# A change to a kernel

A Trainium2 kernel in raw Bass. Each change is traced through the code before it is run; then its result is given, and at the end why.

## The inputs

The reference program's inputs, by name, type and shape:

~~~text
x: float32 [4, 256, 256]
ctx_512: float32 [4, 256, 64]
g_xattn: float32 [1]
g_ffn: float32 [1]
L0_xattn_W0: float32 [8, 64, 32]
L0_xattn_a_self0: float32 [8, 32]
L0_xattn_a_neigh0: float32 [8, 32]
L0_xattn_b0: float32 [8, 32]
L0_xattn_W1: float32 [8, 256, 32]
L0_xattn_a_self1: float32 [8, 32]
L0_xattn_a_neigh1: float32 [8, 32]
L0_xattn_b1: float32 [8, 32]
L0_ffn_w_router: float32 [8, 256]
L0_ffn_wg: float32 [8, 640, 256]
L0_ffn_wu: float32 [8, 640, 256]
L0_ffn_wd: float32 [8, 256, 640]
L0_ffn_sg: float32 [2, 640, 256]
L0_ffn_su: float32 [2, 640, 256]
L0_ffn_sd: float32 [2, 256, 640]
~~~

## The kernel

This version passes the check below. Parts that the changes do not touch are left out, as marked.

~~~python
# ... lines 1 to 3 stand in the diff
F32 = mybir.dt.float32
BF16 = mybir.dt.bfloat16
U32 = mybir.dt.uint32
I32 = mybir.dt.int32
ALU = mybir.AluOpType
ACT = mybir.ActivationFunctionType
AX = mybir.AxisListType
P = 128
B, N, D = 4, 256, 256
F_IN = 64
HEADS, FO = 8, 32
E, NSH, I = 8, 2, 640
T = B * N
HV = N // P
TT = T // P
KC = D // P
IC = I // P
TOPK = 2
SLOT_TILES = TOPK * TT + E - 1
REGION = T + P
REGIONS = E + 1
ROW = D + 8
W_COL, ID_COL = D, D + 1
QUAD = 4
UNITS = HV * HEADS // QUAD
# ... lines 29 to 33 left out
GU = 2 * I
W_EXP = KC * GU + IC * D
GATE_CHUNKS = ((0, 256), (256, 256), (512, 128))
# ... lines 37 to 43 stand in the diff
PEELED = 4
ROUTED_LOOPS = (SLOT_TILES - 1 - PEELED) // SLOTS_IN
N_PARAMS = 2 * LAYERS * D + 2
QUADS = HEADS // QUAD
ORDER = ((0, 0), (1, 0), (2, 0), (0, 1), (3, 0), (1, 1), (2, 1), (3, 1))
STREAM = len(ORDER)
ALL_UNITS = STREAM * UNITS
LAST = STREAM - 1
PAIR = 2
# ... lines 53 to 67 left out
def filler_slots(w):
    if w < FIRST_FILL:
        return ()
    if w < SECOND_FILL:
        first = 2 * (w - FIRST_FILL) - 1
        return tuple((0, s) if 0 <= s < PIECES + len(DOWNS) else None for s in (first, first + 1))
# ... lines 74 to 79 stand in the diff
def build(nc, x, ctx_t, w0, w1, params, bias_t, w_router, w_experts, slots, out):
    with ExitStack() as stack:
        def sb(name, shape, dt=F32):
            return stack.enter_context(nc.sbuf_tensor(name, shape, dt))[(slice(None),) * len(shape)]
        def bank(name, shape, dt=F32):
            return stack.enter_context(nc.psum_tensor(name, shape, dt))[(slice(None),) * len(shape)]
# ... lines 86 to 92 stand in the diff
        router_w = sb("router_w", [P, KC, E])
        tanh_gates = sb("tanh_gates", [P, 2])
        hidden = sb("hidden", [P, NSH * IC * N])
        hid_shared = hidden.rearrange("p (e i n) -> p e i n", e=NSH, i=IC)
        hid = hidden[:, 0:2 * I].rearrange("p (s i) -> p s i", s=2)
        hid_t = hidden[:, 2 * I:4 * I].rearrange("p (s i n) -> p s i n", s=2, i=IC)
        gate_tanh = sb("gate_tanh", [P, 3, N])
        gate_silu = sb("gate_silu", [P, 3, N])
        y_sb = sb("y_sb", [P, HV, D])
        tile_in = sb("tile_in", [P, SLOTS_IN, ROW])
# ... lines 103 to 107 left out
        def carve(shape, dt=F32):
            n = 1
            for s in shape[1:]:
                n *= s
            n = n if dt == F32 else (n + 1) // 2
            a = scratch_at[0]
            scratch_at[0] = a + n
            assert scratch_at[0] <= E * W_EXP
            v = weights[:, a:a + n]
            if dt != F32:
                v = v.bitcast(dt)
            if len(shape) == 3:
                v = v.rearrange("p (a b) -> p a b", a=shape[1])
            return v
        x_in = [carve([P, HV, D]) if n < PAIR else sb(f"x_in{n}", [P, HV, D]) for n in range(B)]
# ... lines 123 to 133 left out
        rest = carve([P, N])
        logits = carve([P, AHEAD, QUAD * N])
        probs_t = carve([P, 2, QUAD * HV * P])
        neg_max = carve([P, AHEAD, QUAD])
        sums = carve([P, PAIR, HV * HEADS])
        o_inv = carve([P, HV * HEADS])
        invb = carve([P, QUADS, N])
        bias = carve([P, 3, LAYERS * QUADS])
        stats = [carve([P, HV, 8]) for c in range(PAIR)]
        att = carve([P, QUADS, N])
        inv_wide = att.rearrange("p a (h f) -> p (a h) f", f=FO)
# ... lines 145 to 150 stand in the diff
        def bias_col(kind, layer, quad):
            a = layer * QUADS + quad
            return bias[:, kind, a:a + 1]
        ps_z = bank("ps_z", [P, 2, 512])
        ps_pt = bank("ps_pt", [P, QUAD * HV * P])
        ps_y = ps_pt.rearrange("p (h c d) -> p h c d", h=HV, c=PAIR)
        ps_f = bank("ps_f", [P, 512])
        ps_t = bank("ps_t", [P, 512])
        ps_o = bank("ps_o", [P, 512])
        ps_gu = bank("ps_gu", [P, 512])
        ps_chunk = (ps_gu, ps_z[:, 0, :], ps_z[:, 1, :])
        ld_w0, ld_w1, ld_router = sem("ld_w0"), sem("ld_w1"), sem("ld_router")
        ld_params0, ld_params = sem("ld_params0"), sem("ld_params")
        ld_x = [sem(f"ld_x{n}") for n in range(B)]
        ld_ctx = [sem(f"ld_ctx{c}") for c in range(PAIR)]
        ld_shared = sem("ld_shared")
        ld_expert = [sem(f"ld_expert{e}") for e in range(E)]
        const_step, ident_ready = sem("const_step"), sem("ident_ready")
        pick8_ready, pick_ready, ramp_ready = sem("pick8_ready"), sem("pick_ready"), sem("ramp_ready")
        gates_ready, prod_ready, wa_step, wa_ready = sem("gates_ready"), sem("prod_ready"), sem("wa_step"), sem("wa_ready")
        dstep, bn_ready, var_ready, inv_ready, mask_ready = sem("dstep"), sem("bn_ready"), sem("var_ready"), sem("inv_ready"), sem("mask_ready")
        mask_step = sem("mask_step")
        pool_passed = sem("pool_passed")
        node_scores, feat_ready, feat_copied, parts_ready = sem("node_scores"), sem("feat_ready"), sem("feat_copied"), sem("parts_ready")
        z_ready, z_copied, bent_ready, max_ready = sem("z_ready"), sem("z_copied"), sem("bent_ready"), sem("max_ready")
        probs_ready, probs_turned = sem("probs_ready"), sem("probs_turned")
        probs_copied = sem("probs_copied")
        o_ready, o_read, exp_ready = sem("o_ready"), sem("o_read"), sem("exp_ready")
        sums_inverted, invb_turned, invb_copied = sem("sums_inverted"), sem("invb_turned"), sem("invb_copied")
        h0_ready, h1_ready, h1_turned, h1_read = sem("h0_ready"), sem("h1_ready"), sem("h1_turned"), sem("h1_read")
        ld_bias, bias_ready = sem("ld_bias"), sem("bias_ready")
# ... lines 182 to 188 stand in the diff
        r_gu, r_tanh, r_silu, r_hid = sem("r_gu"), sem("r_tanh"), sem("r_silu"), sem("r_hid")
        r_ht, r_htc, r_y, r_ysb = sem("r_ht"), sem("r_htc"), sem("r_y"), sem("r_ysb")
        r_ld = [sem(f"r_ld{i}") for i in range(SLOTS_IN)]
        r_xt, r_xtc, r_add = sem("r_xt"), sem("r_xtc"), sem("r_add")
        w_exp = weights.rearrange("p (e w) -> p e w", e=E + NSH)
        router_exp = sb("router_exp", [P, HV, E])
        score_r = sb("score_r", [P, HV, E])
        sel = sb("sel", [P, TOPK, HV * E])
        both_bf = sb("both_bf", [P, HV * E], BF16)
        tmp_r = sb("tmp_r", [P, HV * E])
        best = sb("best", [P, TOPK, HV])
        top_r = sb("top_r", [P, HV])
# ... lines 201 to 207 stand in the diff
        cmp_r = sb("cmp_r", [P, SLOT_TILES * E])
        start_r = sb("start_r", [P, SLOT_TILES])
        expert_f = sb("expert_f", [P, SLOT_TILES])
        expert_i = sb("expert_i", [P, SLOT_TILES], I32)
        row_i = sb("row_i", [P, SLOT_TILES], I32)
        ramp_pri = sb("ramp_pri", [P, E])
        ramp_region = sb("ramp_region", [P, E])
        ramp_128 = sb("ramp_128", [P, TT])
        ramp_tile = sb("ramp_tile", [P, SLOT_TILES])
# ... lines 217 to 224 left out
        def _(sp):
            def load_ctx(n):
                sp.dma_start(ctx_sb[n % PAIR][0:F_IN, :], ctx_t[n]).then_inc(ld_ctx[n % PAIR], 16)
            def load_x(n):
                sp.dma_start(x_in[n], x[n * N:(n + 1) * N, :].rearrange("(h p) d -> p h d", p=P)).then_inc(ld_x[n], 16)
# ... lines 230 to 237 left out
            sp.dma_start(w1_sb, w1.rearrange("(k p) n -> p k n", p=P)).then_inc(ld_w1, 16)
            sp.dma_start(bias[:, 0, :], bias_t).then_inc(ld_bias, 16)
            sp.dma_start(router_w, w_router.rearrange("(k p) e -> p k e", p=P)).then_inc(ld_router, 16)
            for n in range(PAIR, B):
                load_x(n)
            for n in range(PAIR, B):
                sp.wait_ge(feat_ready, n - PAIR + 1)
                load_ctx(n)
            sp.dma_start(w_exp[:, E:E + NSH, :], w_experts[E:E + NSH].rearrange("e p w -> p e w")).then_inc(ld_shared, 16)
            sp.wait_ge(fill_step, 3)
            fill = pad_row.rearrange("p (o r) -> p o r", o=1).to_broadcast([P, REGION // P, ROW])
            for e in range(REGIONS):
                sp.dma_start(slots[e * REGION:(e + 1) * REGION, :].rearrange("(k p) r -> p k r", p=P), fill).then_inc(st_fill, 16)
            sp.dma_start(out[T:T + P, :], zero_row).then_inc(st_fill, 16)
            for e in range(E - LATE):
# ... lines 253 to 261 stand in the diff
                sp.dma_start(tile_in[:, slot, :], slots[bass.ds(row, P), :]).then_inc(r_ld[slot], 16)
            for j in range(SLOTS_IN):
                load_tile(j, j)
            FULL = SLOT_TILES // SLOTS_IN - 1
            with sp.Fori(1, 1 + FULL) as q:
                for s in range(SLOTS_IN):
                    j = SLOTS_IN * q + s
                    sp.wait_ge(r_add, 16 * (j - SLOTS_IN + 1))
                    load_tile(j, s)
            for j in range(SLOTS_IN * (1 + FULL), SLOT_TILES):
                sp.wait_ge(r_add, 16 * (j - SLOTS_IN + 1))
                load_tile(j, j % SLOTS_IN)
            sp.wait_ge(r_add, 16 * SLOT_TILES)
        @block.gpsimd
        def _(pool):
# ... lines 277 to 291 left out
            pool.memset(ones_bf, 1.0).then_inc(ramp_ready, 1)
            pool.memset(below, 1.0).then_inc(const_step, 1)
            pool.wait_ge(const_step, 5)
            pool.affine_select(out=below, in_=below, compare_op=ALU.is_gt, fill=0.0, base=0,
                               pattern=[[1, P]], channel_multiplier=-1).then_inc(ramp_ready, 1)
            for ramp, step, first, mult in ((ramp_pri, -1, E, 0), (ramp_128, P, 0, 0), (ramp_tile, 1, 0, 0),
                                            (ramp_region, REGION, 0, 0), (next_row, REGION, 0, 0), (token_id, P, 0, 1)):
                pool.iota(ramp, pattern=[[step, ramp.shape[1]]], base=first, channel_multiplier=mult,
                          allow_small_or_imprecise_dtypes=True).then_inc(ramp_ready, 1)
            pool.memset(zero_row, 0.0).then_inc(fill_step, 1)
            pool.memset(pad_row, 0.0).then_inc(fill_step, 1)
# ... lines 303 to 327 stand in the diff
                    pool.tensor_scalar(mask[n][:, half, :], x_in[n][:, half, :], stats[c][:, half, 6:7], stats[c][:, half, 7:8],
                                       ALU.subtract, ALU.mult).then_inc(mask_step, 1)
                pool.wait_ge(mask_step, HV * (n + 1))
                pool.tensor_scalar(mask[n], mask[n], 1.0, MASK, ALU.subtract, ALU.mult).then_inc(mask_ready, 1)
            for n in range(B):
# ... lines 333 to 339 left out
                                           w1_sb[:, k, :].rearrange("p (s h f) -> p s h f", s=1, h=HEADS).to_broadcast([P, SIDES, HEADS, FO]),
                                           a_of[:, 1], ALU.mult).then_inc(prod_ready, 1)
# ... lines 342 to 354 stand in the diff
                pool.sem_inc(pool_passed, 1)
                pool.indirect_dma_start(
                    out=out, out_offset=bass.IndirectOffsetOnAxis(ap=tile_in[:, slot, ID_COL:ID_COL + 1].bitcast(U32), axis=0),
                    in_=y_sb[:, y_slot, :], in_offset=None, compute_op=ALU.add).then_inc(r_add, 16)
                pool.wait_ge(r_add, 16 * (j + 1))
            with pool.Fori(0, SLOT_TILES // SLOTS_IN) as q:
                for s in range(SLOTS_IN):
                    add_tile(SLOTS_IN * q + s, s, s % 2)
            for j in range(SLOT_TILES - SLOT_TILES % SLOTS_IN, SLOT_TILES):
                add_tile(j, j % SLOTS_IN, j % 2)
        @block.tensor
        def _(pe):
# ... lines 367 to 402 left out
            def scores(w):
                L, u = w // UNITS, w % UNITS
                half, quad = u // 2, u % 2
                v = parts_t[L % PAIR]
                if u == 0:
                    pe.wait_ge(parts_ready, L + 1)
                if w > 0:
                    pe.wait_ge(z_copied, w)
                for pair in range(QUAD // 2):
                    h = quad * QUAD + 2 * pair
                    pe.matmul(ps_z[:, pair, :], v[0:PART_ROWS, half * P:(half + 1) * P],
                              pick_self[0:PART_ROWS, h:h + 2, :], start=True, stop=False, skip_group_check=True)
                    for i in range(2):
                        mm = pe.matmul(ps_z[:, pair, i * N:(i + 1) * N], pick_neigh[0:PART_ROWS, h + i, :],
                                       v[0:PART_ROWS, :], start=False, stop=True, skip_group_check=True)
                mm.then_inc(z_ready, 1)
# ... lines 419 to 425 left out
            def weigh(w):
                L, u = w // UNITS, w % UNITS
                half, quad = u // 2, u % 2
# ... lines 429 to 442 left out
            def turn_rows(src, done):
                for half in range(HV):
                    for k in range(KC):
                        mm = pe.transpose(ps_t[:, (k * HV + half) * P:(k * HV + half + 1) * P],
                                          src[:, half, k * P:(k + 1) * P], ident)
                mm.then_inc(done, 1)
            def spread_inverse(L):
# ... lines 450 to 453 left out
                for quad in range(QUADS):
                    for half in range(HV):
                        a = half * HEADS + quad * QUAD
                        v = inv_wide[:, a:a + QUAD, :].rearrange("p h f -> p (h f)")
                        mm = pe.transpose(ps_f[:, quad * N + half * P:quad * N + (half + 1) * P], v, ident)
                mm.then_inc(invb_turned, 1)
            def turn_h1(L):
                n = ORDER[L][0]
                pe.wait_ge(h1_ready, n + 1)
                for half in range(HV):
                    for quad in range(QUADS):
                        mm = pe.transpose(ps_t[:, half * D + quad * P:half * D + (quad + 1) * P],
                                          elu[L % PAIR][:, quad, half * P:(half + 1) * P], ident)
# ... lines 467 to 473 stand in the diff
                    for k in range(KC):
                        mm = pe.matmul(dst[:, half * E:(half + 1) * E], x_norm_t[n % PAIR][:, k, half * P:(half + 1) * P],
                                       router_w[:, k, :], start=(k == 0), stop=(k == KC - 1))
                mm.then_inc(router_ready, 1)
            def ranks(n, dst):
                pe.wait_ge(both_ready, n + 1)
                first, second = both_bf[:, 0:E], both_bf[:, E:2 * E]
                pe.matmul(dst[:, 0:E], below, first, start=True, stop=True)
                pe.matmul(dst[:, E:2 * E], below, second, start=True, stop=False)
                pe.matmul(dst[:, E:2 * E], ones_bf, first, start=False, stop=True)
                pe.matmul(dst[:, 2 * E:3 * E], ones_bf, first, start=True, stop=False)
                pe.matmul(dst[:, 2 * E:3 * E], ones_bf, second, start=False, stop=True).then_inc(ranks_ready, 1)
            def gate_up(n, i, dst):
                base = (E + i // IC) * W_EXP
                for part, col in enumerate(gate_col(i % IC)):
                    for k in range(KC):
                        a = base + k * GU + col
                        mm = pe.matmul(dst[:, part * N:(part + 1) * N], weights[:, a:a + P],
                                       x_norm_t[n % PAIR][:, k, :], start=(k == 0), stop=(k == KC - 1))
                mm.then_inc(gu_ready, 1)
            def down(n, half, e, dst):
                for i in range(IC):
                    a = (E + e) * W_EXP + KC * GU + i * D
                    mm = pe.matmul(dst, hid_shared[:, e, i, half * P:(half + 1) * P], weights[:, a:a + D],
# ... lines 498 to 510 stand in the diff
                    gate_up(n, piece, ps_gu)
                else:
                    half, e = DOWNS[piece - PIECES]
                    if piece == PIECES:
                        pe.wait_ge(hid_ready, PIECES * (n + 1))
                    down(n, half, e, ps_gu[:, half * D:(half + 1) * D])
# ... lines 517 to 520 left out
            features(0)
            pe.wait_ge(pick_ready, 2)
# ... lines 523 to 530 stand in the diff
                slots_now = filler_slots(w)
                turn(w)
                if u == 2 and second_layer(L - 1):
                    pe.wait_ge(parts_ready, min(L + 2, STREAM))
                    if w > PLACE_FIRST:
                        pe.wait_ge(ranks_read, 1)
# ... lines 537 to 539 left out
                if slots_now and slots_now[0]:
# ... lines 541 to 549 left out
                if w == PLACE_FIRST:
                    pe.wait_ge(parts_ready, STREAM)
                    ranks(0, ps_t)
                if slots_now and slots_now[1]:
                    filler(slots_now[1])
# ... lines 555 to 558 left out
                if u == 0 and w + UNITS < ALL_UNITS:
                    scores(w + UNITS)
# ... lines 561 to 585 stand in the diff
            pe.wait_ge(invb_copied, STREAM)
            ranks(1, ps_f)
            shared_piece(1, FILLED + 1)
            pe.wait_ge(x_norm_copied, 3)
            turn_h1(LAST)
            for i in range(FILLED + 2, PIECES):
                shared_piece(1, i)
                if i == FILLED + 2:
# ... lines 594 to 615 stand in the diff
                if not isinstance(j, int) or j >= 1:
                    pe.wait_ge(r_xtc, j)
                for k in range(KC):
                    mm = pe.transpose(ps_t[:, k * P:(k + 1) * P], tile_in[:, r % SLOTS_IN, k * P:(k + 1) * P], ident)
                mm.then_inc(r_xt, 1)
            def gate_chunk(q, r, c, off):
                j = SLOTS_IN * q + r
                c0, cw = GATE_CHUNKS[c]
# ... lines 624 to 631 left out
                mm.then_inc(r_gu, 1)
# ... lines 633 to 635 left out
            def turn_hidden(q, r):
                j = SLOTS_IN * q + r
                pe.wait_ge(r_hid, 3 * j + 3)
                if not isinstance(j, int) or j >= 1:
                    pe.wait_ge(r_htc, j)
                for i in range(IC):
                    mm = pe.transpose(ps_pt[:, i * P:(i + 1) * P], hid[:, r % 2, i * P:(i + 1) * P], ident)
                mm.then_inc(r_ht, 1)
            def down_tile(q, r):
                j = SLOTS_IN * q + r
                off = expert_at(q, r)
                pe.wait_ge(r_htc, j + 1)
                if not isinstance(j, int) or j >= 1:
                    pe.wait_ge(r_ysb, j)
                for i in range(IC):
                    mm = pe.matmul(ps_o[:, 0:D], hid_t[:, r % 2, i, :],
                                   weights[:, bass.ds(off + (KC * GU + i * D), D)], start=(i == 0), stop=(i == IC - 1))
                mm.then_inc(r_y, 1)
            def step(q, r):
                s = SLOTS_IN * q + r
                inner = not isinstance(s, int)
# ... lines 657 to 680 stand in the diff
            act.dma_start(w0_sb[0:F_IN, :], w0).then_inc(ld_w0, 16)
            act.dma_start(ctx_sb[0][0:F_IN, :], ctx_t[0]).then_inc(ld_ctx[0], 16)
# ... lines 683 to 688 left out
            act.activation(tanh_gates, gates, ACT.Tanh).then_inc(gates_ready, 1)
# ... lines 690 to 694 left out
            def copy_scores(w):
                act.wait_ge(z_ready, w + 1)
                act.activation(logits[:, w % AHEAD, :], ps_z.rearrange("p a n -> p (a n)"), ACT.Copy).then_inc(z_copied, 1)
            def exponent(w):
                L, u = w // UNITS, w % UNITS
                act.wait_ge(max_ready, w + 1)
                for i in range(QUAD):
                    v = logits[:, w % AHEAD, i * N:(i + 1) * N]
                    s = u * QUAD + i
                    ins = act.activation(v, v, ACT.Exp, bias=neg_max[:, w % AHEAD, i:i + 1], scale=-1.0,
                                         accum_out=sums[:, L % PAIR, s:s + 1])
                ins.then_inc(probs_ready, 1)
            def copy_turned(w):
                act.wait_ge(probs_turned, w + 1)
                act.activation(probs_t[:, w % 2, :], ps_pt, ACT.Copy).then_inc(probs_copied, 1)
# ... lines 710 to 719 left out
            def copy_x_norm(n):
                act.wait_ge(x_norm_turned, n + 1)
                act.activation(x_norm_t[n % PAIR].rearrange("p k n -> p (k n)"), ps_t, ACT.Copy).then_inc(x_norm_copied, 1)
            def router_exponent(n, src):
# ... lines 724 to 726 left out
                act.activation(router_exp, src[:, 0:HV * E].rearrange("p (a e) -> p a e", a=HV), ACT.Exp, scale=-1.0).then_inc(router_exped, 1)
            def tanh_piece(n, i, s):
                act.wait_ge(gu_ready, PIECES * n + i + 1)
                act.activation(gate_tanh[:, s, :], ps_chunk[s][:, 0:N], ACT.Tanh, scale=0.5).then_inc(tanh_ready, 1)
            def store_base(n):
                act.wait_ge(y_saved, n + 1)
                act.dma_start(out[n * N:(n + 1) * N, :].rearrange("(h p) d -> p h d", p=P), y_sb).then_inc(st_base, 16)
# ... lines 734 to 742 stand in the diff
                if w + 3 < ALL_UNITS:
                    copy_scores(w + 3)
                if u == 0 and L > 0:
                    copy_inverse(L - 1)
                if w in COPY_X_NORM:
# ... lines 748 to 768 stand in the diff
            elu_exponent(LAST)
            for i in range(FILLED + 1, PIECES):
                shared_tanh(1, i)
                if i == FILLED + 2:
# ... lines 773 to 775 left out
            for n in range(PAIR, B):
                for i in range(PIECES):
# ... lines 778 to 784 stand in the diff
            def step(q, r):
# ... lines 786 to 802 stand in the diff
                    step(q, r)
            for s in range(PEELED + SLOTS_IN * ROUTED_LOOPS, SLOT_TILES + 1):
                step(0, s)
        @block.vector
        def _(dve):
# ... lines 808 to 830 left out
            def row_stats(src, c, nth):
                for half in range(HV):
                    dve.bn_stats(stats[c][:, half, 0:6], src[:, half, :]).then_inc(bn_ready, 1)
# ... lines 834 to 837 left out
                dve.tensor_scalar(stats[c][:, :, 7:8], stats[c][:, :, 7:8], EPS, None, ALU.add).then_inc(var_ready, 1)
# ... lines 839 to 850 left out
            def mask_max(w):
# ... lines 852 to 855 left out
                dve.wait_ge(z_copied, w + 1)
# ... lines 857 to 869 left out
            def divide(L):
# ... lines 871 to 873 left out
                dve.tensor_tensor(att, ps_o.rearrange("p (a n) -> p a n", a=QUADS), invb, ALU.mult).then_inc(o_read, 1)
# ... lines 875 to 885 left out
            def add_attention(n):
                dve.wait_ge(h1_turned, n + 1)
                dve.scalar_tensor_tensor(out=x_in[n], in0=ps_t.rearrange("p (h d) -> p h d", h=HV), scalar=tanh_gates[:, 0:1],
                                         in1=x_in[n], op0=ALU.mult, op1=ALU.add).then_inc(h1_read, 1)
                dve.wait_ge(h1_read, n + 1)
                row_stats(x_in[n], n % PAIR, B + n)
# ... lines 892 to 901 stand in the diff
                dve.scalar_tensor_tensor(out=gate_silu[:, s, 0:w], in0=gate_tanh[:, s, 0:w], scalar=1.0, in1=gate,
                                         op0=ALU.add, op1=ALU.mult).then_inc(ready_silu, 1)
# ... lines 904 to 906 left out
            def shared_piece(n, i, s):
                silu_up(PIECES * n + i, tanh_ready, silu_ready, hid_ready, s, N, ps_chunk[s][:, 0:N],
                        ps_chunk[s][:, N:2 * N], hid_shared[:, i // IC, i % IC, :])
            def save_base(n, src):
                dve.wait_ge(y_ready, n + 1)
                if n > 0:
                    dve.wait_ge(st_base, 16 * n)
                dve.scalar_tensor_tensor(out=y_sb, in0=src, scalar=tanh_gates[:, 1:2], in1=x_in[n],
                                         op0=ALU.mult, op1=ALU.add).then_inc(y_saved, 1)
# ... lines 916 to 936 left out
            def place(n, src):
                c = n % PAIR
                link(dve.tensor_tensor(top_r, best[:, 0, :], best[:, 1, :], ALU.add))
# ... lines 940 to 942 left out
                dve.tensor_tensor(next_row, next_row, src[:, HV * E:(HV + 1) * E], ALU.add).then_inc(ranks_read, 1)
                dve.wait_ge(ranks_read, n + 1)
# ... lines 945 to 957 stand in the diff
                link(dve.tensor_tensor(ev, fill_r.rearrange("p (e o) -> p e o", o=1).to_broadcast([P, E, TT]),
                                       ramp_128.rearrange("p (o t) -> p o t", o=1).to_broadcast([P, E, TT]), ALU.is_gt))
# ... lines 960 to 967 left out
                ramp_over = ramp_tile.rearrange("p (t o) -> p t o", o=1).to_broadcast([P, SLOT_TILES, E])
                link(dve.tensor_tensor(cv, over_tiles(tiles_r[:, prev, :], SLOT_TILES), ramp_over, ALU.is_le))
                link(dve.tensor_reduce(expert_f, cv, AX.X, ALU.add))
                dve.tensor_scalar(expert_i, expert_f, float(E - 1), None, ALU.min)
                link(dve.tensor_tensor(cv, cv, over_tiles(tiles_r[:, 0, :], SLOT_TILES), ALU.mult))
                link(dve.tensor_reduce(start_r, cv, AX.X, ALU.add))
                link(dve.tensor_tensor(start_r, ramp_tile, start_r, ALU.subtract))
                link(dve.tensor_scalar(start_r, start_r, float(P), None, ALU.mult))
                dve.scalar_tensor_tensor(out=row_i, in0=expert_f, scalar=float(REGION), in1=start_r,
# ... lines 977 to 985 stand in the diff
            mask_max(0)
            mask_stats(1)
# ... lines 988 to 990 left out
            for w in range(ALL_UNITS):
                L, u = w // UNITS, w % UNITS
                slots_now = filler_slots(w)
# ... lines 994 to 1008 left out
                if w == 2:
                    project_second(2)
                    dve.wait_ge(gates_ready, 1)
                    dve.wait_ge(ramp_ready, RAMPS)
# ... lines 1013 to 1043 left out
            save_base(1, ps_y[:, :, 1, :])
            for n in range(PAIR, B):
                for i in range(PIECES):
# ... lines 1047 to 1050 left out
                        choose(3, 1)
                    if n == PAIR and i == 6:
                        place(3, ps_o)
# ... lines 1054 to 1060 stand in the diff
                        ps_chunk[c][:, cw:2 * cw], hid[:, r % 2, c0:c0 + cw])
            def scale_output(q, r):
                j = SLOTS_IN * q + r
                dve.wait_ge(r_y, j + 1)
                if not isinstance(j, int) or j >= 2:
                    dve.wait_ge(r_add, 16 * (j - 1))
                dve.tensor_scalar(y_sb[:, r % 2, :], ps_o[:, 0:D], tile_in[:, r % SLOTS_IN, W_COL:W_COL + 1], None, ALU.mult
                                  ).then_inc(r_ysb, 1)
# ... lines 1069 to 1082 stand in the diff
                    step(q, r)
            for s in range(PEELED + SLOTS_IN * ROUTED_LOOPS, SLOT_TILES + 2):
                step(0, s)
def kernel(x, ctx_512, g_xattn, g_ffn, L0_xattn_W0, L0_xattn_a_self0, L0_xattn_a_neigh0, L0_xattn_b0,
           L0_xattn_W1, L0_xattn_a_self1, L0_xattn_a_neigh1, L0_xattn_b1, L0_ffn_w_router, L0_ffn_wg,
           L0_ffn_wu, L0_ffn_wd, L0_ffn_sg, L0_ffn_su, L0_ffn_sd):
    import numpy as np
    import concourse.bacc as bacc
    from concourse import mybir
    from concourse.bass_utils import run_bass_kernel_spmd
# ... lines 1093 to 1097 left out
        for c0, cw in GATE_CHUNKS:
# ... lines 1099 to 1116 left out
    args = {n: nc.dram_tensor(n, a.shape, mybir.dt.from_np(a.dtype), kind="ExternalInput").ap()
            for n, a in arrays.items()}
    args["slots"] = nc.dram_tensor("slots", (REGIONS * REGION, ROW), mybir.dt.float32, kind="Internal").ap()
    args["out"] = nc.dram_tensor("out", (T + P, D), mybir.dt.float32, kind="ExternalOutput").ap()
# ... lines 1121 to 1123 left out
~~~

## The check

Each version is built for the chip and then run in the instruction-level simulator with its race detector on. The run must end, and the outputs must be finite and agree with the reference within bounds. A version can fail by a data race, a semaphore race, a deadlock, NaN or inf, wrong values, a read of memory that it has not written, or a refusal by the build. The simulator fills memory that was never written with NaN and refuses most reads of bytes that still belong to an earlier tile.

## Change 1, to the kernel above

~~~diff
--- before.py
+++ after.py
@@ -1,3 +1,4 @@
+import itertools
 from contextlib import ExitStack
 import concourse.bass as bass
 from concourse import mybir
@@ -37,7 +38,7 @@
 PARTS = 3
 SIDES = 2
 PART_ROWS = 32 * PARTS
-RAMPS = 12
+RAMPS = 16
 PIECES = NSH * IC
 DOWNS = ((0, 0), (0, 1), (1, 0), (1, 1))
 SLOTS_IN = 6
@@ -74,6 +75,8 @@
     first = 2 * (w - SECOND_FILL) - 1
     return tuple((1, s) if s >= 0 else None for s in (first, first + 1))
 FILLED = 2 * (ALL_UNITS - SECOND_FILL) - 1
+def piece_bank(n, i):
+    return (PIECES * (n - 1) + i) % 3 if n > 0 else 0
 def gate_col(i):
     c0, cw = GATE_CHUNKS[i * P // 256]
     return 2 * c0 + i * P - c0, 2 * c0 + cw + i * P - c0
@@ -86,7 +89,7 @@
         def sem(name):
             return stack.enter_context(nc.semaphore(name))
         weights = sb("weights", [P, (E + NSH) * W_EXP])
-        rows = [[sb(f"rows{c}{k}", [P, HV, ROW]) for k in range(TOPK)] for c in range(PAIR)]
+        late_rows = [[sb(f"rows{n}{k}", [P, HV, ROW]) for k in range(TOPK)] for n in range(PAIR, B)]
         x_norm_t = [sb(f"x_norm_t{c}", [P, KC, N]) for c in range(PAIR)]
         att_exp = sb("att_exp", [P, HV, D])
         ident = sb("ident", [P, P])
@@ -145,6 +148,7 @@
         elu = [carve([P, QUADS, N]) for c in range(PAIR)]
         h0_t = [carve([P, KC, N]) for n in range(PAIR)] + [
             v.rearrange("p (k n) -> p k n", k=KC) for v in (spare_in[:, 2 * HV * D:3 * HV * D], spare_t)]
+        rows = [[carve([P, HV, ROW]) for k in range(TOPK)] for n in range(PAIR)] + late_rows
         wa_prod = [att_exp] + elu
         a_of = params_sb[:, 0:2 * LAYERS * D].rearrange("p (l s h f) -> p l s h f", l=LAYERS, s=SIDES, h=HEADS)
         gates = params_sb[:, 2 * LAYERS * D:2 * LAYERS * D + 2]
@@ -182,7 +186,7 @@
         x_norm_ready, x_norm_turned, x_norm_copied = sem("x_norm_ready"), sem("x_norm_turned"), sem("x_norm_copied")
         rows_copied, router_ready, router_exped = sem("rows_copied"), sem("router_ready"), sem("router_exped")
         both_ready, ranks_ready, ranks_read = sem("both_ready"), sem("ranks_ready"), sem("ranks_read")
-        sent_ready, st_rows = sem("sent_ready"), sem("st_rows")
+        sent_ready, st_early_rows, st_late_rows = sem("sent_ready"), sem("st_early_rows"), sem("st_late_rows")
         gu_ready, tanh_ready, silu_ready, hid_ready = sem("gu_ready"), sem("tanh_ready"), sem("silu_ready"), sem("hid_ready")
         y_ready, y_saved, st_base = sem("y_ready"), sem("y_saved"), sem("st_base")
         fill_step, st_fill, table_ready = sem("fill_step"), sem("st_fill"), sem("table_ready")
@@ -201,7 +205,7 @@
         before = sb("before", [P, HV * E])
         next_row = sb("next_row", [P, E])
         pos_f = sb("pos_f", [P, TOPK, HV])
-        pos = sb("pos", [P, PAIR, TOPK, HV], U32)
+        pos = sb("pos", [P, B, TOPK, HV], U32)
         token_id = sb("token_id", [P, HV])
         fill_r = sb("fill_r", [P, E])
         tiles_r = sb("tiles_r", [P, 3, E])
@@ -253,9 +257,10 @@
                 sp.dma_start(w_exp[:, e, :], w_experts[e]).then_inc(ld_expert[e], 16)
             sp.wait_ge(x_norm_ready, HV * B)
             sp.wait_ge(y_saved, PAIR)
+            sp.wait_ge(st_early_rows, 16 * TOPK * HV * PAIR)
             for e in range(E - LATE, E):
                 sp.dma_start(w_exp[:, e, :], w_experts[e]).then_inc(ld_expert[e], 16)
-            sp.wait_ge(st_rows, 16 * TOPK * TT)
+            sp.wait_ge(st_late_rows, 16 * TOPK * HV * (B - PAIR))
             sp.wait_ge(table_ready, 1)
             def load_tile(j, slot):
                 row = sp.value_load(row_i[0:1, bass.ds(j, 1)], min_val=0, max_val=REGION * REGIONS - P)
@@ -303,25 +308,25 @@
             pool.wait_ge(fill_step, 2)
             pool.iota(pad_row[:, ID_COL:ID_COL + 1].bitcast(I32), pattern=[[0, 1]], base=T,
                       channel_multiplier=1).then_inc(fill_step, 1)
-            for c in range(PAIR):
+            for n in range(B):
                 for k in range(TOPK):
-                    pool.memset(rows[c][k][:, :, ID_COL + 1:ROW], 0.0).then_inc(ramp_ready, 1)
+                    pool.memset(rows[n][k][:, :, ID_COL + 1:ROW], 0.0).then_inc(ramp_ready, 1)
             def power(nth, c):
                 pool.wait_ge(var_ready, nth + 1)
                 pool.tensor_tensor(stats[c][:, :, 7:8], stats[c][:, :, 7:8], minus_half.rearrange("p (a o) -> p a o", o=1),
                                    ALU.pow).then_inc(inv_ready, 1)
-            def copy_rows(n, c):
+            def copy_rows(n):
                 pool.wait_ge(x_norm_ready, HV * n + HV)
                 pool.sem_inc(pool_passed, 1)
-                pool.tensor_copy(rows[c][1][:, :, 0:D], rows[c][0][:, :, 0:D]).then_inc(rows_copied, 1)
-            def send_rows(n, c):
+                pool.tensor_copy(rows[n][1][:, :, 0:D], rows[n][0][:, :, 0:D]).then_inc(rows_copied, 1)
+            def send_rows(n):
                 pool.wait_ge(sent_ready, n + 1)
                 pool.sem_inc(pool_passed, 1)
                 for k in range(TOPK):
                     for half in range(HV):
                         pool.indirect_dma_start(
-                            out=slots, out_offset=bass.IndirectOffsetOnAxis(ap=pos[:, c, k, half:half + 1], axis=0),
-                            in_=rows[c][k][:, half, :], in_offset=None).then_inc(st_rows, 16)
+                            out=slots, out_offset=bass.IndirectOffsetOnAxis(ap=pos[:, n, k, half:half + 1], axis=0),
+                            in_=rows[n][k][:, half, :], in_offset=None).then_inc(st_early_rows if n < PAIR else st_late_rows, 16)
             def make_mask(n, c):
                 pool.wait_ge(inv_ready, n + 1)
                 for half in range(HV):
@@ -342,13 +347,13 @@
             for n in range(B):
                 if n == 2:
                     pool.wait_ge(st_fill, 16 * (REGIONS + 1))
-                    send_rows(0, 0)
+                    send_rows(0)
                 if n == 3:
-                    send_rows(1, 1)
+                    send_rows(1)
                 power(B + n, n % PAIR)
-                copy_rows(n, n % PAIR)
+                copy_rows(n)
             for n in range(PAIR, B):
-                send_rows(n, n % PAIR)
+                send_rows(n)
             pool.wait_ge(st_base, 16 * B)
             def add_tile(j, slot, y_slot):
                 pool.wait_ge(r_ysb, j + 1)
@@ -467,7 +472,7 @@
                 mm.then_inc(h1_turned, 1)
             def turn_x_norm(n):
                 pe.wait_ge(x_norm_ready, HV * (n + 1))
-                turn_rows(rows[n % PAIR][0], x_norm_turned)
+                turn_rows(rows[n][0], x_norm_turned)
             def router(n, dst):
                 pe.wait_ge(x_norm_copied, n + 1)
                 for half in range(HV):
@@ -498,13 +503,25 @@
                                    start=(e == 0 and i == 0), stop=(e == NSH - 1 and i == IC - 1))
                 if half == HV - 1 and e == NSH - 1:
                     mm.then_inc(y_ready, 1)
+            def shared_piece(n, i):
+                m = PIECES * (n - 1) + i
+                if i == 0:
+                    pe.wait_ge(x_norm_copied, n + 1)
+                if m == 0:
+                    pe.wait_ge(y_saved, 1)
+                if m == 1:
+                    pe.wait_ge(z_copied, ALL_UNITS)
+                if m >= 3:
+                    pe.wait_ge(hid_ready, PIECES * n + i - 2)
+                gate_up(n, i, ps_chunk[piece_bank(n, i)])
             def filler(slot):
                 n, piece = slot
+                if n > 0:
+                    shared_piece(n, piece)
+                    return
                 if piece == 0:
                     pe.wait_ge(ld_shared, 16)
                     pe.wait_ge(x_norm_copied, n + 1)
-                    if n > 0:
-                        pe.wait_ge(y_saved, n)
                 if piece < PIECES:
                     if piece > 0:
                         pe.wait_ge(hid_ready, PIECES * n + piece)
@@ -523,8 +540,8 @@
             scores(0)
             score_nodes(1)
             scores(1)
+            scores(2)
             features(1)
-            scores(2)
             scores(3)
             for w in range(ALL_UNITS):
                 L, u = w // UNITS, w % UNITS
@@ -561,25 +578,13 @@
                 if w in TURN_X_NORM:
                     pe.wait_ge(h1_read, TURN_X_NORM[w] + 1)
                     turn_x_norm(TURN_X_NORM[w])
-            def shared_piece(n, i):
-                m = PIECES * (n - 1) + i - FILLED
-                if i == 0:
-                    pe.wait_ge(x_norm_copied, n + 1)
-                if m == 0:
-                    pe.wait_ge(hid_ready, PIECES + FILLED)
-                if m == 1:
-                    pe.wait_ge(z_copied, ALL_UNITS)
-                if m >= 3:
-                    pe.wait_ge(hid_ready, PIECES * n + i - 2)
-                gate_up(n, i, ps_chunk[m % 3])
-            def shared_down(n, e):
+            def shared_down(n, e, half):
                 pe.wait_ge(hid_ready, PIECES * n + IC * (e + 1))
-                if e == 0:
+                if e == 0 and half == 0:
                     pe.wait_ge(probs_copied, ALL_UNITS)
                     if n > PAIR:
                         pe.wait_ge(y_saved, n - 1)
-                for half in range(HV):
-                    down(n, half, e, ps_y[:, half, n % PAIR, :])
+                down(n, half, e, ps_y[:, half, n % PAIR, :])
             weigh(ALL_UNITS - 1)
             turn_x_norm(2)
             shared_piece(1, FILLED)
@@ -594,22 +599,23 @@
                     pe.wait_ge(ranks_read, 2)
                     router(2, ps_f)
             turn_x_norm(3)
-            shared_down(1, 0)
+            for half in range(HV):
+                shared_down(1, 0, half)
             pe.wait_ge(o_read, STREAM)
             ranks(2, ps_o)
-            shared_down(1, 1)
+            for half in range(HV):
+                shared_down(1, 1, half)
             pe.wait_ge(router_exped, 3)
             router(3, ps_f)
-            for n in range(PAIR, B):
-                for i in range(PIECES):
-                    shared_piece(n, i)
-                    if n == PAIR and i == 5:
-                        pe.wait_ge(ranks_read, 3)
-                        ranks(3, ps_o)
-                for e in range(NSH):
-                    shared_down(n, e)
-            for e in range(E):
-                pe.wait_ge(ld_expert[e], 16)
+            for i in range(PIECES):
+                shared_piece(2, i)
+                if i == 5:
+                    pe.wait_ge(ranks_read, 3)
+                    ranks(3, ps_o)
+            for e, half in itertools.product(range(NSH), range(HV)):
+                shared_down(2, e, half)
+            for i in range(PIECES):
+                shared_piece(3, i)
             def turn_in(q, r):
                 j = SLOTS_IN * q + r
                 pe.wait_ge(r_ld[r % SLOTS_IN], 16 * (q + r // SLOTS_IN + 1))
@@ -657,24 +663,31 @@
                 off = expert_at(q, r) if inner or s < SLOT_TILES else None
                 if off is not None:
                     gate_chunk(q, r, 0, off)
-                if inner or s >= 2:
-                    down_tile(q, r - 2)
+                if inner or s + 1 < SLOT_TILES:
+                    turn_in(q, r + 1)
+                if inner or s >= 1:
+                    turn_hidden(q, r - 1)
                 if off is not None:
                     gate_chunk(q, r, 1, off)
                     gate_chunk(q, r, 2, off)
-                if inner or s + 1 < SLOT_TILES:
-                    turn_in(q, r + 1)
-                if inner or 1 <= s <= SLOT_TILES:
-                    turn_hidden(q, r - 1)
+                if inner or s >= 1:
+                    down_tile(q, r - 1)
+            for half in range(HV):
+                shared_down(3, 0, half)
+            shared_down(3, 1, 0)
             pe.wait_ge(table_ready, 1)
+            turn_in(0, 0)
+            shared_down(3, 1, 1)
+            for e in range(E):
+                pe.wait_ge(ld_expert[e], 16)
+            step(0, 0)
             pe.wait_ge(y_saved, B)
-            turn_in(0, 0)
-            for s in range(PEELED):
+            for s in range(1, PEELED):
                 step(0, s)
             with pe.Fori(0, ROUTED_LOOPS) as q:
                 for r in range(PEELED, PEELED + SLOTS_IN):
                     step(q, r)
-            for s in range(PEELED + SLOTS_IN * ROUTED_LOOPS, SLOT_TILES + 2):
+            for s in range(PEELED + SLOTS_IN * ROUTED_LOOPS, SLOT_TILES + 1):
                 step(0, s)
         @block.scalar
         def _(act):
@@ -734,9 +747,9 @@
             copy_features(0)
             copy_scores(0)
             copy_scores(1)
+            exponent(0)
+            copy_scores(2)
             copy_features(1)
-            copy_scores(2)
-            exponent(0)
             for w in range(ALL_UNITS):
                 L, u = w // UNITS, w % UNITS
                 slots_now = filler_slots(w)
@@ -748,21 +761,21 @@
                     copy_x_norm(COPY_X_NORM[w])
                 if u == 2 and 2 <= L + 1 < STREAM:
                     copy_features(L + 1)
-                copy_turned(w)
                 if w + 1 < ALL_UNITS:
                     exponent(w + 1)
                 if slots_now and slots_now[0] and slots_now[0][1] < PIECES:
-                    tanh_piece(slots_now[0][0], slots_now[0][1], 0)
+                    tanh_piece(*slots_now[0], piece_bank(*slots_now[0]))
                 if u == 1 and L > 0:
                     elu_exponent(L - 1)
+                copy_turned(w)
                 if w in COPY_X_NORM:
                     router_exponent(COPY_X_NORM[w], ps_t)
                 if slots_now and slots_now[1] and slots_now[1][1] < PIECES:
-                    tanh_piece(slots_now[1][0], slots_now[1][1], 0)
+                    tanh_piece(*slots_now[1], piece_bank(*slots_now[1]))
                 if w == SECOND_FILL:
                     store_base(0)
             def shared_tanh(n, i):
-                tanh_piece(n, i, (PIECES * (n - 1) + i - FILLED) % 3)
+                tanh_piece(n, i, piece_bank(n, i))
             copy_inverse(LAST)
             copy_x_norm(2)
             shared_tanh(1, FILLED)
@@ -778,7 +791,10 @@
                     shared_tanh(n, i)
                     if i == 0:
                         store_base(n - 1)
-            store_base(B - 1)
+            def tanh_chunk(s, c):
+                cw = GATE_CHUNKS[c][1]
+                act.wait_ge(r_gu, 3 * s + c + 1)
+                act.activation(gate_tanh[:, c, 0:cw], ps_chunk[c][:, 0:cw], ACT.Tanh, scale=0.5).then_inc(r_tanh, 1)
             def copy_in(q, r):
                 act.wait_ge(r_xt, SLOTS_IN * q + r + 1)
                 act.activation(tile_t[:, r % 2, :, :].rearrange("p a b -> p (a b)"), ps_t[:, 0:D], ACT.Copy).then_inc(r_xtc, 1)
@@ -786,17 +802,20 @@
                 s = SLOTS_IN * q + r
                 inner = not isinstance(s, int)
                 if inner or s < SLOT_TILES:
-                    for c, (c0, cw) in enumerate(GATE_CHUNKS):
-                        act.wait_ge(r_gu, 3 * s + c + 1)
-                        act.activation(gate_tanh[:, c, 0:cw], ps_chunk[c][:, 0:cw], ACT.Tanh, scale=0.5).then_inc(r_tanh, 1)
+                    tanh_chunk(s, 0)
                 if inner or s + 1 < SLOT_TILES:
                     copy_in(q, r + 1)
                 if inner or s >= 1:
                     act.wait_ge(r_ht, s)
                     act.activation(hid_t[:, (r - 1) % 2, :, :].rearrange("p a b -> p (a b)"), ps_pt[:, 0:I], ACT.Copy
                                    ).then_inc(r_htc, 1)
+                if inner or s < SLOT_TILES:
+                    tanh_chunk(s, 1)
+                    tanh_chunk(s, 2)
             copy_in(0, 0)
-            for s in range(PEELED):
+            step(0, 0)
+            store_base(B - 1)
+            for s in range(1, PEELED):
                 step(0, s)
             with act.Fori(0, ROUTED_LOOPS) as q:
                 for r in range(PEELED, PEELED + SLOTS_IN):
@@ -892,10 +911,8 @@
             def normalise(n):
                 c = n % PAIR
                 dve.wait_ge(inv_ready, B + n + 1)
-                if n >= PAIR:
-                    dve.wait_ge(st_rows, 16 * TOPK * HV * (n - PAIR + 1))
                 for half in range(HV):
-                    dve.tensor_scalar(rows[c][0][:, half, 0:D], x_in[n][:, half, :], stats[c][:, half, 6:7], stats[c][:, half, 7:8],
+                    dve.tensor_scalar(rows[n][0][:, half, 0:D], x_in[n][:, half, :], stats[c][:, half, 6:7], stats[c][:, half, 7:8],
                                       ALU.subtract, ALU.mult).then_inc(x_norm_ready, 1)
             def silu_up(n, ready_tanh, ready_silu, ready_hid, s, w, gate, up, dst):
                 dve.wait_ge(ready_tanh, n + 1)
@@ -945,13 +962,13 @@
                 dve.wait_ge(rows_copied, n + 1)
                 for k in range(TOPK):
                     link(dve.tensor_tensor(best[:, k, :], best[:, k, :], top_r, ALU.mult))
-                    dve.tensor_scalar(rows[c][k][:, :, W_COL:W_COL + 1], best[:, k, :].rearrange("p (t o) -> p t o", o=1),
+                    dve.tensor_scalar(rows[n][k][:, :, W_COL:W_COL + 1], best[:, k, :].rearrange("p (t o) -> p t o", o=1),
                                       tanh_gates[:, 1:2], None, ALU.mult)
-                    dve.tensor_copy(rows[c][k][:, :, ID_COL:ID_COL + 1].bitcast(I32), token_id.rearrange("p (t o) -> p t o", o=1))
+                    dve.tensor_copy(rows[n][k][:, :, ID_COL:ID_COL + 1].bitcast(I32), token_id.rearrange("p (t o) -> p t o", o=1))
                     link(dve.tensor_tensor(sel[:, k, :], sel[:, k, :], before, ALU.mult))
                     link(dve.tensor_reduce(pos_f[:, k, :], te(sel[:, k, :]), AX.X, ALU.add))
                 link(dve.tensor_scalar(token_id, token_id, float(N), None, ALU.add))
-                dve.tensor_copy(pos[:, c, :, :], pos_f).then_inc(sent_ready, 1)
+                dve.tensor_copy(pos[:, n, :, :], pos_f).then_inc(sent_ready, 1)
             def make_table():
                 ev = cmp_r[:, 0:E * TT].rearrange("p (e t) -> p e t", e=E)
                 link(dve.tensor_tensor(fill_r, next_row, ramp_region, ALU.subtract))
@@ -977,9 +994,9 @@
                                          op0=ALU.mult, op1=ALU.add).then_inc(table_ready, 1)
             def filled_piece(slot):
                 if slot and slot[1] < PIECES:
-                    shared_piece(slot[0], slot[1], 0)
+                    shared_piece(*slot, piece_bank(*slot))
             def tail_piece(n, i):
-                shared_piece(n, i, (PIECES * (n - 1) + i - FILLED) % 3)
+                shared_piece(n, i, piece_bank(n, i))
             project_first()
             mask_stats(0)
             split_scores(0)
@@ -1054,7 +1071,6 @@
                     if n == PAIR and i == 7:
                         make_table()
                 save_base(n, ps_y[:, :, n % PAIR, :])
-            dve.wait_ge(st_base, 16 * B)
             def hidden_chunk(q, r, c):
                 c0, cw = GATE_CHUNKS[c]
                 silu_up(3 * (SLOTS_IN * q + r) + c, r_tanh, r_silu, r_hid, c, cw, ps_chunk[c][:, 0:cw],
@@ -1069,14 +1085,16 @@
             def step(q, r):
                 s = SLOTS_IN * q + r
                 inner = not isinstance(s, int)
-                if inner or s < SLOT_TILES:
-                    hidden_chunk(q, r, 0)
                 if inner or s >= 2:
                     scale_output(q, r - 2)
                 if inner or s < SLOT_TILES:
+                    hidden_chunk(q, r, 0)
                     hidden_chunk(q, r, 1)
                     hidden_chunk(q, r, 2)
-            for s in range(PEELED):
+            for s in range(2):
+                step(0, s)
+            dve.wait_ge(st_base, 16 * B)
+            for s in range(2, PEELED):
                 step(0, s)
             with dve.Fori(0, ROUTED_LOOPS) as q:
                 for r in range(PEELED, PEELED + SLOTS_IN):
~~~

### Trace

1. Inventory of the diff.
 - `itertools` import; `RAMPS` 12 to 16; new `piece_bank(n, i)`.
 - `rows`: batches 0 and 1 carved from `weights`, batches 2 and 3 as `late_rows`; `pos` holds B entries; `st_rows` splits into `st_early_rows` and `st_late_rows`.
 - SP: an extra wait before the late experts. Pool: memsets, copies and sends indexed by n.
 - PE: `shared_piece` moves up and serves the fillers; `scores(2)` moves before `features(1)`; per-half `shared_down`; a new tail and a new routed `step`.
 - ACT: `exponent(0)` earlier, `copy_turned(w)` later, `tanh_chunk` split, `store_base(B - 1)` after `step(0, 0)`.
 - DVE: the `st_rows` wait is gone; `scale_output` goes first; `wait_ge(st_base, 16 * B)` moves after two steps.

2. Constants. `ramp_ready` gets 1 (ones_bf) + 1 (below) + 6 iotas + B*TOPK = 8 memsets = 16 = `RAMPS`. PIECES = 10, UNITS = 4, ALL_UNITS = 32, TT = 8, SLOT_TILES = 23, ROUTED_LOOPS = 18 // 6 = 3.

3. Space. Four row buffers of 2*264*4 bytes remain as own tensors, as before; `pos` grows by 32 bytes. The carve adds 4*528 = 2112 words, and `assert scratch_at[0] <= E * W_EXP` guards it. The carve's start and AHEAD are not printed, so this total cannot be formed.

4. Can a late expert load land on carved rows still in use? Readers of `rows[0..1]` are the Pool copy, `turn_x_norm` and the sends. Sends number 2*2*2 = 8, so 128, and SP waits `st_early_rows, 16 * TOPK * HV * PAIR` = 128. The Pool copy precedes `sent_ready` through `rows_copied`. PE's transposes precede `x_norm_copied`, then the pieces, then `y_saved` 2, also awaited. DVE's W and ID columns precede `sent_ready`. The loads come last. The Trainium skill's DMA page says only the full count means data has landed; both sums are waited in full.

5. Row contents. Columns 0:D come from `normalise` or `copy_rows`, 256 and 257 from `place`, 258:264 from the memset over `rows[n][k]`, now for all four n. All 264 are written before a send. Dropping DVE's `st_rows` wait leaves no reuse unguarded: every n has its own rows and `pos`. SP's late wait is 128 for the other eight sends, so every slot row is ordered before `load_tile`.

6. Rotating banks: does a batch 1 filler in `ps_z` meet live scores? For m = 0 the bank is `ps_gu`, guarded by `y_saved` 1. For m = 1, `ps_z[:, 0]`, the line `pe.wait_ge(z_copied, ALL_UNITS)` demands all 32 copies. m = 2 follows it in PE order; m = 3 waits `hid_ready` 11, so piece 0 was consumed.
 Could m = 1 sit before `scores(31)` and hang? The tail issues pieces FILLED, FILLED+1 and FILLED+2 of ten, so FILLED is at most 7 and SECOND_FILL at least 28. Piece 1 is then at w = 29 or later, while ACT copies score 31 at w = 28 and PE issues it by w = 27. No hang. ACT and DVE use the same `piece_bank`, so `gate_tanh` and bank agree.

7. Front order. ACT runs copies 0 and 1, `exponent(0)`, copy 2, `copy_features(1)`. `exponent(0)` needs `mask_max(0)`, which waits z_copied 1. PE's `scores(2)` needs z_copied 2, and only then comes `features(1)`. DVE's `mask_max(0)` precedes `mask_stats(1)` and shows no need of features 1. No cycle.

8. `copy_turned(w)` behind `exponent(w + 1)`, slot-0 tanh and `elu_exponent`. The danger is that one of these needs probs_copied w+1. The post-loop `weigh(ALL_UNITS - 1)` places weigh one unit behind, so in unit w PE needs only copy w-1. `turn(w)` and the first filler precede any use of copy w. `copy_inverse(L - 1)` ran at u = 0, before the elu at u = 1. DVE's lines 994 to 1008 and 1013 to 1043 are left out; printed lines show no cycle. Logits reuse: `copy_scores(w + 3)` still follows `copy_turned(w - 1)`.

9. Tail for n = 3. `shared_piece(3, 0..9)` keeps its place after the batch 2 downs. `shared_down(3, 0, 0)` writes the same bank as save_base(2) reads. It waits hid_ready 35, produced by DVE after save_base(2) in its queue, so no bank collision. Halves are different banks, so splitting the accumulation keeps each group's `first_mm` separate, as the skill's PSUM page requires.

10. `turn_in(0, 0)` before y_saved 4: it writes `ps_t`, last read by copy_x_norm(3); `shared_piece(3, 0)` waited x_norm_copied 4. Its tile needs table_ready and late sends, made by DVE during n = 2. `step(0, 0)` writes the three chunk banks; both e = 1 downs waited hid_ready 40, so DVE finished pieces 27, 28, 29 and their `gate_tanh` slots. DVE overwrites `hid` only after r_gu, behind the downs in PE order, and matmuls complete in order by the skill's TensorE page. `tile_t`'s definition is left out.

11. `ps_pt`, `ps_o` and `store_base`. `turn_hidden(0, 0)` overwrites `ps_y` in step 1, after `pe.wait_ge(y_saved, B)`. ACT's step 0 needs only r_gu 1 to 3 and r_xt 2, all from PE's step 0, so store_base(3) is reached. DVE steps 0 and 1 write no `y_sb`; the st_base 64 wait precedes scale_output(0).

12. Routed loop, middle s = 10. PE: gate 0, turn_in(11) needing r_xtc 11, turn_hidden(9) needing r_hid 30 from DVE step 9, gates 1 and 2, down(9) needing r_htc 10 and r_ysb 9. ACT: tanh 0, copy_in(11), hid_t(9) on r_ht 10, then tanh 1 and 2, matching PE's order. DVE: scale_output(8) needs r_y 9, issued at PE step 9; it yields r_ysb 9. Closed.
 Overwrites: hid_t of 9 replaces 7's, whose down ran at PE step 8, before r_ht 10. `hid` of 10 replaces 8's, turned at step 9. `tile_t` of 11 replaces 9's, read at step 9.

13. Ends. PE now runs to s = 23: turn_hidden(22), down(22). ACT copies hid_t(22) at 23; DVE scales 21 at 23 and 22 at 24. At s = 0 the s >= 1 parts drop out. All 23 tiles are served once.

14. Weighing: no fault follows from printed lines. The riskiest new access is the late expert DMA over the carved rows, closed by `sp.wait_ge(st_early_rows, 16 * TOPK * HV * PAIR)`; next is the chunk banks in `step(0, 0)`, closed by hid_ready 40. The remaining doubt is the carve total and unseen loop lines. The forecast is a pass.

Verdict before the run: it passes the check (chance of passing: 80 in 100).

### Result

The version passed the check. It also gave the right result on a Trainium2 chip.

## Why change 1 passed

A near version failed with a data race:

~~~text
RaceCondition: Single-core race (core 0)
WRITE(pos) without proper synchronization with prior op READ(pos) that updates st_rows to 16, but this WRITE only waited on st_rows >= 0.
Prior Instruction I-505 :  PL DMACopy out=[dt.float32@slots_set:[[264, 10368], [1, 264]]] in=[dt.float32@weights_set+27758:[[38400, 128], [1, 264]], dt.uint32@pos_set:[[8, 128], [1, 1]], R[Pool_last_index_503]] queue=qPoolDynamic mode=Copy oob_is_err=True cce_op=AluOpType.bypass single_packet=False ant_dge_precooked=False  update:S[st_rows]+=16
[cut]
~~~

From that version to this one (the hunks that bear on the fault; 2 others are left out):

~~~diff
--- before.py
+++ after.py
@@ -206,5 +206,5 @@
         next_row = sb("next_row", [P, E])
         pos_f = sb("pos_f", [P, TOPK, HV])
-        pos = sb("pos", [P, PAIR, TOPK, HV], U32)
+        pos = sb("pos", [P, B, TOPK, HV], U32)
         token_id = sb("token_id", [P, HV])
         fill_r = sb("fill_r", [P, E])
@@ -320,5 +320,5 @@
                 pool.sem_inc(pool_passed, 1)
                 pool.tensor_copy(rows[n][1][:, :, 0:D], rows[n][0][:, :, 0:D]).then_inc(rows_copied, 1)
-            def send_rows(n, c):
+            def send_rows(n):
                 pool.wait_ge(sent_ready, n + 1)
                 pool.sem_inc(pool_passed, 1)
@@ -326,6 +326,6 @@
                     for half in range(HV):
                         pool.indirect_dma_start(
-                            out=slots, out_offset=bass.IndirectOffsetOnAxis(ap=pos[:, c, k, half:half + 1], axis=0),
-                            in_=rows[n][k][:, half, :], in_offset=None).then_inc(st_rows, 16)
+                            out=slots, out_offset=bass.IndirectOffsetOnAxis(ap=pos[:, n, k, half:half + 1], axis=0),
+                            in_=rows[n][k][:, half, :], in_offset=None).then_inc(st_early_rows if n < PAIR else st_late_rows, 16)
             def make_mask(n, c):
                 pool.wait_ge(inv_ready, n + 1)
@@ -348,11 +348,11 @@
                 if n == 2:
                     pool.wait_ge(st_fill, 16 * (REGIONS + 1))
-                    send_rows(0, 0)
+                    send_rows(0)
                 if n == 3:
-                    send_rows(1, 1)
+                    send_rows(1)
                 power(B + n, n % PAIR)
                 copy_rows(n)
             for n in range(PAIR, B):
-                send_rows(n, n % PAIR)
+                send_rows(n)
             pool.wait_ge(st_base, 16 * B)
             def add_tile(j, slot, y_slot):
@@ -969,5 +969,5 @@
                     link(dve.tensor_reduce(pos_f[:, k, :], te(sel[:, k, :]), AX.X, ALU.add))
                 link(dve.tensor_scalar(token_id, token_id, float(N), None, ALU.add))
-                dve.tensor_copy(pos[:, c, :, :], pos_f).then_inc(sent_ready, 1)
+                dve.tensor_copy(pos[:, n, :, :], pos_f).then_inc(sent_ready, 1)
             def make_table():
                 ev = cmp_r[:, 0:E * TT].rearrange("p (e t) -> p e t", e=E)
~~~

The easiest place to break is the removed DVE wait `dve.wait_ge(st_rows, 16 * TOPK * HV * (n - PAIR + 1))` in `normalise`. In the passing kernel it held batch 2 until batch 0's four sends had landed (64). Since `place(n)` follows on the same DVE queue, it guarded `pos` as well as `rows`.

The near version had already given `rows` one buffer set per batch, but kept `pos` at `[P, PAIR, TOPK, HV]`, written through `pos[:, c, :, :]`. The message names the prior read, I-505: a Pool DMA to `slots` that takes its offsets from `pos` and raises `st_rows` to 16. The writer had waited only on `st_rows >= 0`. The printed text cuts off before naming it; likely it is DVE's `pos` copy for batch 2, which reuses batch 0's slot.

This version declares `pos` as `[P, B, TOPK, HV]`, and both `dve.tensor_copy(pos[:, n, :, :], pos_f)` and `ap=pos[:, n, k, half:half + 1]` index by n. No slot is rewritten, so no wait is needed. The rule comes from the message: a compute write must be synchronized with the completion of the DMA that reads the bytes.

The semaphore split is separate. The DMA page warns that a threshold on a shared semaphore can be filled by a later DMA's increments. No printed run shows that fault.

The trace in hindsight. Step 5 decided it: "every n has its own rows and `pos`". Step 14 nevertheless ranked the late expert load first, while the near version broke at `pos`.

Step 10 is false in "late sends, made by DVE": Pool issues them with `pool.indirect_dma_start`, and DVE raises `sent_ready`.

Step 3 left the carve total open. The near message likely fills it: rows begin at 27758, 27758 + 2112 = 29870, and E * W_EXP = 8 * 3840 = 30720.

Steps 6 and 8 rested on left-out lines: where PE issues `scores(31)` and the middle of the loops. Step 7 also leaned on the partly printed `mask_max`. The pass settles these doubts for the simulator's run; the chip result was reported separately.

To carry over. When a change drops a wait because one buffer became per-batch, list every other buffer that the same wait protected, including the offset table an indirect DMA reads, and check that each is per-batch or still guarded.
